# A change to a kernel

A Trainium2 kernel in raw Bass. Each change is traced through the code before it is run; then its result is given, and at the end why.

## The inputs

The reference program's inputs, by name, type and shape:

~~~text
x: float32 [3125, 128]
src: int32 [50000]
dst: int32 [50000]
edge_type_200: int32 [50000]
edge_type_8: int32 [50000]
edge_weight: float32 [50000]
node_type_8: int32 [3125]
L0_gnn_z: float32 [200, 128]
L0_gnn_Wc_w: float32 [256, 128]
L0_gnn_P_w: float32 [384, 128]
L0_gnn_y_w: float32 [128, 8]
L0_gnn_residual_weight: float32 [1]
L1_gnn_W: float32 [128, 128]
L1_gnn_att_src: float32 [4, 32]
L1_gnn_att_dst: float32 [4, 32]
L1_gnn_bias: float32 [128]
L1_gnn_gamma: float32 [128]
L1_gnn_beta: float32 [128]
L2_gnn_W: float32 [128, 128]
L2_gnn_a_src: float32 [1, 4, 32]
L2_gnn_a_dst: float32 [1, 4, 32]
L3_gnn_w_comp_k: float32 [8, 4]
L3_gnn_w_basis_k: float32 [4, 16384]
L3_gnn_w_comp_q: float32 [8, 4]
L3_gnn_w_basis_q: float32 [4, 16384]
L3_gnn_w_comp_v: float32 [8, 4]
L3_gnn_w_basis_v: float32 [4, 16384]
L3_gnn_w_comp_a: float32 [8, 4]
L3_gnn_w_basis_a: float32 [4, 16384]
L3_gnn_relation_pri: float32 [8, 8]
L3_gnn_relation_att: float32 [8, 8, 16, 16]
L3_gnn_relation_msg: float32 [8, 8, 16, 16]
L3_gnn_loop_weight: float32 [128, 128]
L3_gnn_bias: float32 [128]
~~~

## The kernel

This version passes the check below. Parts that the changes do not touch are left out, as marked.

~~~python
import numpy as np
import concourse.bass as bass
import concourse.mybir as mybir
from contextlib import ExitStack, contextmanager
F32 = mybir.dt.float32
BF16 = mybir.dt.bfloat16
I32 = mybir.dt.int32
ALU = mybir.AluOpType
ACT = mybir.ActivationFunctionType
AX = mybir.AxisListType
P = 128
N_NODES = 3125
N_EDGES = 50000
D = 128
WINDOWS = -(-N_NODES // P)
LAST_NODES = N_NODES - (WINDOWS - 1) * P
N_PAD = WINDOWS * P
EDGE_TILES = -(-N_EDGES // P)
GROUP = 4
RING = 4
USED_STEPS = EDGE_TILES + WINDOWS - 1
TRIPS = -(-USED_STEPS // (GROUP * RING))
# ... lines 23 to 28 stand in the diff
FULL_TILES = N_EDGES // P
TAIL = N_EDGES - FULL_TILES * P
LAST_ROWS = FULL_TILES - (IC - 1) * IP
# ... lines 32 to 34 left out
HALF_RELS = RELS // 2
TYPES = 8
BASES = 4
SLOPE = 0.2
GAT_ROW = D + 4
H8, H4 = 8, 4
# ... lines 41 to 45 left out
def unique(c, name):
    c.serial += 1
    return f"{name}_{c.serial}"
@contextmanager
def semaphore(nc, c, name):
    handle = nc.alloc_semaphore(unique(c, name))
    c.semaphores.append(handle)
    yield handle
# ... lines 54 to 58 left out
class Chain:
    def __init__(self, engine, sem):
        self.engine, self.sem, self.n = engine, sem, 0
    def __call__(self, instruction):
        self.n += 1
        instruction.then_inc(self.sem, 1)
        self.engine.wait_ge(self.sem, self.n)
def done(q):
    return q + 1 + RING
def before(q, ring=RING):
# ... lines 69 to 71 left out
def load_constants(nc, c, a):
    with semaphore(nc, c, "const_done") as const_done, semaphore(nc, c, "x_loaded") as x_loaded, \
            semaphore(nc, c, "vec_done") as vec_done, nc.sbuf_tensor(unique(c, "iota_i"), [P, 512], I32) as iota_i, \
            nc.sbuf_tensor(unique(c, "down_i"), [P, 2], I32) as down_i, nc.Block() as block:
        @block.gpsimd
        def _(pool):
            nc.gpsimd.memset(c.ident[:], 0.0).then_inc(const_done, 1)
            pool.wait_ge(const_done, 1)
            nc.gpsimd.affine_select(out=c.ident[:], in_=c.ident[:], compare_op=ALU.not_equal, fill=1.0, base=0,
                                    pattern=[[-1, P]], channel_multiplier=1).then_inc(const_done, 1)
            nc.gpsimd.iota(iota_i[:], pattern=[[1, 512]], base=0, channel_multiplier=0).then_inc(const_done, 1)
            nc.gpsimd.iota(down_i[:], pattern=[[HALF_RELS, 2]], base=0, channel_multiplier=1).then_inc(const_done, 1)
        @block.vector
        def _(dve):
            chain = Chain(dve, vec_done)
            chain(nc.vector.memset(c.x[:], 0.0))
            chain(nc.vector.memset(c.ones[:], 1.0))
            dve.wait_ge(const_done, 4)
            chain(nc.vector.tensor_copy(c.down[:], down_i[:]))
            chain(nc.vector.tensor_copy(c.ident_b[:], c.ident[:]))
            chain(nc.vector.tensor_copy(c.iota[:], iota_i[:]))
        @block.sync
        def _(sp):
            sp.wait_ge(vec_done, 1)
            whole = (WINDOWS - 1) * P
            sp.dma_start(c.x[:, 0:WINDOWS - 1, :], a["x"][0:whole, :].rearrange("(w n) d -> n w d", n=P)).then_inc(x_loaded, 16)
            sp.dma_start(c.x[0:LAST_NODES, WINDOWS - 1, :], a["x"][whole:N_NODES, :]).then_inc(x_loaded, 16)
            sp.wait_ge(x_loaded, 32)
def build_steps(nc, c, a):
    with ExitStack() as st:
        def sb(name, shape, dt=F32):
            return st.enter_context(nc.sbuf_tensor(unique(c, name), shape, dt))
# ... lines 104 to 110 left out
        after = sb("after", [IP, STEPS])
# ... lines 112 to 121 left out
        vec_done = st.enter_context(semaphore(nc, c, "vec_done"))
# ... lines 123 to 126 left out
        block = st.enter_context(nc.Block())
        sources = [(a["dst"], 0), (a["dst"], 1), (a["src"], 0), (a["edge_type_200"], 0), (a["edge_type_8"], 0)]
        @block.sync
        def _(sp):
            sp.wait_ge(cleared, 6)
            n = 0
            for k in range(6):
                source, off = (a["edge_weight"], 0) if k == 5 else sources[k]
                to = nat[:, 5] if k == 5 else nat_i[:, k]
                rows = (IC - 1) * IP
                sp.dma_start(to[:, 0:IC - 1, :],
                             source[off:off + rows * P].rearrange("(c p e) -> p c e", p=IP, e=P)).then_inc(loaded, 16)
                sp.dma_start(to[0:LAST_ROWS, IC - 1, :],
                             source[off + rows * P:off + FULL_TILES * P].rearrange("(p e) -> p e", e=P)).then_inc(loaded, 16)
# ... lines 141 to 145 left out
        def _(pool):
            nc.gpsimd.iota(tile_i[:], pattern=[[IP, IC]], base=0, channel_multiplier=1).then_inc(tiles_numbered, 1)
        @block.vector
        def _(dve):
# ... lines 150 to 191 left out
            dve.sem_inc(taken, 1)
# ... lines 193 to 212 left out
        def _(pe):
# ... lines 214 to 220 left out
            for k in range(NCH):
                for i in range(IC):
                    last = nc.tensor.matmul(c.banks[k // 4][0:CH, (k % 4) * P:(k % 4 + 1) * P],
                                            pick[:, i, k * CH:(k + 1) * CH], nat[:, 0, i, :],
                                            start=i == 0, stop=i == IC - 1)
            last.then_inc(by_chunk, 1)
            for k in range(2):
                for i in range(IC):
                    last = nc.tensor.matmul(c.banks[2 + k][0:H8, 0:STEPS], ends[:, k, i, :], pick[:, i, :],
# ... lines 230 to 239 stand in the diff
                for k in range(NCH):
                    last = nc.tensor.transpose(c.banks[b][0:CH, k * P:(k + 1) * P], source[:, k * CH:(k + 1) * CH], c.ident[:])
                last.then_inc(turned, 1)
        @block.vector
        def _(dve):
            nc.vector.memset(row_pad[:], -1.0).then_inc(copied, 1)
            for b in range(2):
                dve.wait_ge(turned, b + 1)
                nc.vector.tensor_copy(row_parts[:, b].rearrange("s k e -> s (k e)"), c.banks[b][0:CH, :]).then_inc(copied, 1)
        @block.sync
        def _(sp):
            sp.wait_ge(copied, 3)
# ... lines 252 to 258 stand in the diff
    chain(nc.vector.tensor_single_scalar(c.mean[:], c.mean[:], 1.0 / D, ALU.mult))
    chain(nc.vector.tensor_tensor(c.h[:], c.x[:], c.mean[:].unsqueeze(2).to_broadcast(wide), ALU.subtract))
    chain(nc.vector.tensor_tensor(c.wide_a[:], c.h[:], c.h[:], ALU.mult))
    chain(nc.vector.tensor_reduce(c.rstd[:], c.wide_a[:], AX.X, ALU.add))
# ... lines 263 to 265 left out
    chain(nc.vector.tensor_tensor(c.h[:], c.h[:], c.rstd[:].unsqueeze(2).to_broadcast(wide), ALU.mult))
    chain(nc.vector.tensor_single_scalar(c.h[:], c.h[:], 0.0, ALU.max))
def normalise(nc, c):
    with semaphore(nc, c, "stats_ready") as c.stats_ready, semaphore(nc, c, "root_ready") as c.root_ready, \
            semaphore(nc, c, "vec_done") as vec_done, nc.Block() as block:
        @block.vector
        def _(dve):
            layernorm(nc, c, Chain(dve, vec_done))
        @block.scalar
        def _(act):
            act.wait_ge(c.stats_ready, 1)
            nc.scalar.activation(c.rstd[:], c.rstd[:], ACT.Sqrt).then_inc(c.root_ready, 1)
def transpose_windows(nc, c, source, to):
    groups = -(-WINDOWS // 4)
    with semaphore(nc, c, "group_ready") as group_ready, semaphore(nc, c, "group_taken") as group_taken, nc.Block() as block:
        @block.tensor
        def _(pe):
            for g in range(groups):
                if g >= 4:
                    pe.wait_ge(group_taken, g - 3)
                for w in range(4 * g, min(4 * g + 4, WINDOWS)):
                    last = nc.tensor.transpose(c.banks[g % 4][:, (w % 4) * P:(w % 4 + 1) * P], source[:, w, :], c.ident[:])
                last.then_inc(group_ready, 1)
        @block.scalar
        def _(act):
            for g in range(groups):
                n = (min(4 * g + 4, WINDOWS) - 4 * g) * P
                act.wait_ge(group_ready, g + 1)
                nc.scalar.copy(to[:, 4 * g * P:4 * g * P + n], c.banks[g % 4][:, 0:n]).then_inc(group_taken, 1)
def project(nc, c, weights, width, to):
    with semaphore(nc, c, "window_ready") as window_ready, semaphore(nc, c, "window_taken") as window_taken, nc.Block() as block:
        @block.tensor
        def _(pe):
            for w in range(WINDOWS):
                if w >= 4:
                    pe.wait_ge(window_taken, w - 3)
                nc.tensor.matmul(c.banks[w % 4][:, 0:width], c.h_t[:, w * P:(w + 1) * P], weights,
                                 start=True, stop=True).then_inc(window_ready, 1)
        @block.scalar
        def _(act):
            for w in range(WINDOWS):
                act.wait_ge(window_ready, w + 1)
                nc.scalar.copy(to[:, w, 0:width], c.banks[w % 4][:, 0:width]).then_inc(window_taken, 1)
def split_three(nc, chain, value, parts, rest):
    chain(nc.vector.tensor_copy(parts[0], value))
    chain(nc.vector.tensor_tensor(rest, value, parts[0], ALU.subtract))
    chain(nc.vector.tensor_copy(parts[1], rest))
    chain(nc.vector.tensor_tensor(rest, rest, parts[1], ALU.subtract))
    chain(nc.vector.tensor_copy(parts[2], rest))
def edge_softmax(nc, c, heads):
    hd = heads
    with ExitStack() as st:
# ... lines 318 to 324 left out
        vec_done = st.enter_context(semaphore(nc, c, "vec_done"))
        turned = st.enter_context(semaphore(nc, c, "logits_turned"))
# ... lines 327 to 334 left out
        block = st.enter_context(nc.Block())
# ... lines 336 to 339 left out
        def _(pe):
            pe.wait_ge(masked, 1)
            for k in range(NCH):
# ... lines 343 to 346 left out
                last.then_inc(turned, 1)
# ... lines 348 to 367 left out
        def _(dve):
            chain = Chain(dve, vec_done)
            nc.vector.tensor_tensor(c.logits[:, 0:hd, :], c.logits[:, 0:hd, :],
                                    c.outside[:].unsqueeze(1).to_broadcast([P, hd, STEPS]), ALU.add).then_inc(masked, 1)
            for k in range(NCH):
                dve.wait_ge(turned, k + 1)
# ... lines 374 to 403 left out
            dve.sem_inc(maxima, 1)
# ... lines 405 to 410 left out
        def _(act):
            for h in range(hd):
                act.wait_ge(args, h + 1)
                nc.scalar.activation(c.shares[:, :, h], c.logits[:, h, :], ACT.Exp)
# ... lines 415 to 419 left out
    _, windows = nc.values_load_multi_w_load_instructions(
        c.window_i[0:1, bass.ds(q * GROUP, GROUP)], engines=[engine.engine], min_val=0, max_val=WINDOWS - 1,
        skip_runtime_bounds_check_because="build_steps clamps every window to 0..WINDOWS - 1")
    return windows
def pass_b(nc, c, heads):
    width = D + 2 * heads
    with ExitStack() as st:
        def sb(name, shape, dt=F32):
            return st.enter_context(nc.sbuf_tensor(unique(c, name), shape, dt))
# ... lines 429 to 432 left out
        parts = [sb(f"part{k}", [P, RING, GROUP, width], BF16) for k in range(3)]
# ... lines 434 to 447 left out
        block = st.enter_context(nc.Block())
# ... lines 449 to 451 left out
        def _(sp):
            with sp.Fori(0, TRIPS) as t:
                for g in range(RING):
                    q = t * RING + g
                    sp.wait_ge(weighted_ready, q + 1)
                    sp.dma_start(values[:, g].rearrange("p u d -> p (u d)"),
                                 c.stash[:, bass.ds(q * (GROUP * D), GROUP * D)]).then_inc(values_in[g], 16)
        @block.gpsimd
        def _(pool):
            pool.sem_inc(part2_ready, RING)
            with pool.Fori(0, TRIPS) as t:
                for g in range(RING):
                    q = t * RING + g
                    pool.wait_ge(part1_ready, done(q))
                    pool.sem_inc(issue, 1)
                    nc.gpsimd.tensor_tensor(parts[2][:, g], rest[:, g], parts[1][:, g], ALU.subtract).then_inc(part2_ready, 1)
# ... lines 468 to 543 left out
def attention(nc, c, heads, pass_a):
    with nc.sbuf_tensor(unique(c, c.layer + "_logits"), [P, heads, STEPS], F32) as c.logits:
        pass_a()
        with nc.sbuf_tensor(unique(c, c.layer + "_shares"), [P, STEPS, 2 * heads], F32) as c.shares:
# ... lines 548 to 556 left out
def compare_row(nc, c, to, row, half=0):
    return nc.vector.tensor_scalar(to, row, c.down[0:to.shape[0], half:half + 1], None, ALU.is_equal)
def pass_a_gat(nc, c, table, parts, weighted):
    with ExitStack() as st:
        def sb(name, shape, dt=F32):
            return st.enter_context(nc.sbuf_tensor(unique(c, name), shape, dt))
        rows = sb("rows", [P, RING, GROUP, GAT_ROW])
# ... lines 564 to 576 left out
        block = st.enter_context(nc.Block())
        @block.gpsimd
        def _(pool):
            with pool.Fori(0, TRIPS) as t:
                for g in range(RING):
# ... lines 582 to 585 left out
                    pool.sem_inc(issue, 1)
                    gather_group(nc, rows, g, table, idx, gathered[g])
        @block.sync
        def _(sp):
            for g in range(RING):
                sp.sem_inc(stored[g], 16)
            with sp.Fori(0, TRIPS) as t:
# ... lines 593 to 596 left out
                for g in range(RING):
                    q = t * RING + g
                    sp.wait_ge(gathered[g], t * (16 * GROUP) + 16 * GROUP)
                    sp.sem_inc(issue, 1)
                    sp.dma_start(c.stash[:, bass.ds(q * (GROUP * D), GROUP * D)].rearrange("p (u d) -> p u d", d=D),
                                 rows[:, g, :, 0:D]).then_inc(stored[g], 16)
# ... lines 603 to 605 left out
        def _(dve):
            for sem in (logits_out, onehot_ready, dst_summed):
                dve.sem_inc(sem, RING)
            nc.vector.tensor_copy(idx[:], c.idx_src[:, 0:RING * GROUP]).then_inc(idx_ready, RING)
            with dve.Fori(0, TRIPS) as t:
# ... lines 611 to 615 left out
                for g in range(RING):
# ... lines 617 to 621 left out
                    nc.vector.tensor_reduce(dst_term[:, g], c.banks[g][:, 0:GROUP * 3 * H4].rearrange("p (u k h) -> p u h k", k=3, h=H4),
                                            AX.X, ALU.add).then_inc(dst_summed, 1)
# ... lines 624 to 628 left out
        def _(pe):
            pe.sem_inc(fetched, RING)
# ... lines 631 to 641 left out
def pass_a_hgt(nc, c, table, parts):
    with ExitStack() as st:
        def sb(name, shape, dt=F32):
            return st.enter_context(nc.sbuf_tensor(unique(c, name), shape, dt))
        rows = sb("rows", [P, RING, GROUP, 2 * D])
# ... lines 647 to 649 left out
        product = sb("product", [P, 2, GROUP, D])
# ... lines 651 to 661 left out
        block = st.enter_context(nc.Block())
        @block.gpsimd
        def _(pool):
            with pool.Fori(0, TRIPS) as t:
                for g in range(RING):
# ... lines 667 to 670 left out
                    pool.sem_inc(issue, 1)
                    gather_group(nc, rows, g, table, idx, gathered[g])
        @block.sync
        def _(sp):
            for g in range(RING):
                sp.sem_inc(stored[g], 16)
            with sp.Fori(0, TRIPS) as t:
# ... lines 678 to 681 left out
                for g in range(RING):
                    q = t * RING + g
                    sp.wait_ge(gathered[g], t * (16 * GROUP) + 16 * GROUP)
                    sp.sem_inc(issue, 1)
                    sp.dma_start(c.stash[:, bass.ds(q * (GROUP * D), GROUP * D)].rearrange("p (u d) -> p u d", d=D),
                                 rows[:, g, :, D:2 * D]).then_inc(stored[g], 16)
# ... lines 688 to 690 left out
        def _(dve):
            for sem in (product_ready, scores_ready, scores_out, onehot_ready):
                dve.sem_inc(sem, RING)
            nc.vector.tensor_copy(idx[:], c.idx_typed[:, 0:RING * GROUP]).then_inc(idx_ready, RING)
            with dve.Fori(0, TRIPS) as t:
# ... lines 696 to 700 left out
                for g in range(RING):
# ... lines 702 to 712 left out
                    nc.vector.tensor_reduce(scores[:, g % 2].rearrange("p u h -> p (u h)"),
                                            product[:, g % 2].rearrange("p u (h k) -> p (u h) k", h=H8),
                                            AX.X, ALU.add).then_inc(scores_ready, 1)
# ... lines 716 to 719 left out
        def _(pe):
            pe.sem_inc(fetched, RING)
# ... lines 722 to 732 left out
def pass_a_relational(nc, c, table, z_parts, dst_parts, y_w, rel_count):
    with ExitStack() as st:
        def sb(name, shape, dt=F32):
            return st.enter_context(nc.sbuf_tensor(unique(c, name), shape, dt))
        rows = sb("rows", [P, RING, GROUP, 2 * D])
# ... lines 738 to 762 left out
        block = st.enter_context(nc.Block())
        pre_banks, value_banks, count_banks, logit_banks = (c.banks[k:k + 2] for k in (0, 2, 4, 6))
        @block.gpsimd
        def _(pool):
            with pool.Fori(0, TRIPS) as t:
                for g in range(RING):
# ... lines 769 to 772 left out
                    pool.sem_inc(issue, 1)
                    gather_group(nc, rows, g, table, idx, gathered[g])
        @block.sync
        def _(sp):
            for g in range(RING):
                sp.sem_inc(stored[g], 16)
            def load(q, g):
# ... lines 780 to 785 stand in the diff
                for g in range(RING):
                    q = t * RING + g
                    load(q + 2, (g + 2) % RING)
                    sp.wait_ge(values_ready, done(q))
                    sp.sem_inc(issue, 1)
# ... lines 791 to 797 left out
        def _(dve):
            nc.vector.memset(rel_count[:], 0.0).then_inc(cleared, 1)
            for sem in (values_ready, hots_ready, leaky_ready):
                dve.sem_inc(sem, RING)
            dve.sem_inc(added, 2 * GROUP)
# ... lines 803 to 844 left out
        def _(pe):
            for sem in (pre_ready, rel_values, counted, scored):
                pe.sem_inc(sem, RING)
# ... lines 848 to 883 left out
        def _(act):
            act.sem_inc(logits_out, RING)
            act.sem_inc(sloped_ready, RING)
            with act.Fori(0, TRIPS) as t:
                for g in range(RING):
# ... lines 889 to 893 left out
                    act.sem_inc(issue, 1)
                    nc.scalar.copy(c.logits[:, :, bass.ds(q * GROUP, GROUP)],
                                   logit_banks[g % 2][:, 0:GROUP * H8].rearrange("p (u h) -> p h u", h=H8)).then_inc(logits_out, 1)
def relation_sums(nc, c, rel_count, z_rows, to):
    with nc.sbuf_tensor(unique(c, "count_t"), [HALF_RELS, 2, 2, P], F32) as count_t, \
            semaphore(nc, c, "counts_turned") as turned, semaphore(nc, c, "counts_copied") as copied, \
# ... lines 900 to 904 left out
        def _(pe):
            def turn(w):
                if w >= 2:
                    pe.wait_ge(copied, w - 1)
# ... lines 909 to 911 left out
                last.then_inc(turned, 1)
            turn(0)
            for w in range(WINDOWS):
                if w + 1 < WINDOWS:
                    turn(w + 1)
                pe.wait_ge(copied, w + 1)
# ... lines 918 to 924 left out
        def _(act):
            for w in range(WINDOWS):
                act.wait_ge(turned, w + 1)
                if w >= 2:
                    act.wait_ge(window_ready, w - 1)
                nc.scalar.copy(count_t[:, w % 2].rearrange("p b n -> p (b n)"), turned_bank(w)).then_inc(copied, 1)
        @block.vector
        def _(dve):
            for w in range(WINDOWS):
                dve.wait_ge(window_ready, w + 1)
                nc.vector.tensor_copy(to[:, w, :], c.banks[4 + w % 4][:, 0:2 * D]).then_inc(window_taken, 1)
def layer0(nc, c, a):
    wide, per_head = [P, WINDOWS, D], [P, WINDOWS, H8, D // H8]
    normalise(nc, c)
    with ExitStack() as st:
        def sb(name, shape, dt=F32):
            return st.enter_context(nc.sbuf_tensor(unique(c, name), shape, dt))
# ... lines 942 to 945 left out
        with ExitStack() as inner:
            def sbi(name, shape, dt=F32):
                return inner.enter_context(nc.sbuf_tensor(unique(c, name), shape, dt))
            parts = [sbi(f"dst_part{k}", [P, WINDOWS, D], BF16) for k in range(3)]
            z_parts = [sbi(f"z_part{k}", [HALF_RELS, 2, 2 * D], BF16) for k in range(3)]
            with ExitStack() as pre:
# ... lines 952 to 959 left out
                with semaphore(nc, c, "weights_in") as weights_in, nc.Block() as block:
                    @block.sync
                    def _(sp):
                        for to, source in ((w_node[:, 0], a["L0_gnn_P_w"][D:2 * D, :]), (w_node[:, 1], a["L0_gnn_Wc_w"][0:D, :]),
                                           (w_node[:, 2], a["L0_gnn_P_w"][0:D, :]), (w_rel[:, 0], a["L0_gnn_P_w"][2 * D:3 * D, :]),
                                           (w_rel[:, 1], a["L0_gnn_Wc_w"][D:2 * D, :]), (y_w[:], a["L0_gnn_y_w"]),
                                           (z[:], a["L0_gnn_z"].rearrange("(b r) d -> r b d", b=2))):
                            sp.dma_start(to, source).then_inc(weights_in, 16)
                        sp.wait_ge(weights_in, 16 * 7)
                transpose_windows(nc, c, c.h, c.h_t)
                project(nc, c, w_node[:].rearrange("p k d -> p (k d)"), 3 * D, proj)
                with semaphore(nc, c, "z_turned") as z_turned, semaphore(nc, c, "z_t_ready") as z_t_ready, \
                        semaphore(nc, c, "z_projected") as z_projected, semaphore(nc, c, "z_rows_ready") as z_rows_ready, \
                        semaphore(nc, c, "vec_done") as vec_done, semaphore(nc, c, "tables_out") as tables_out, nc.Block() as block:
# ... lines 974 to 984 left out
                    def _(act):
                        act.wait_ge(z_turned, 1)
                        nc.scalar.copy(z_t[:], c.banks[0][:, 0:RELS]).then_inc(z_t_ready, 1)
                        act.wait_ge(z_projected, 1)
                        for b in range(2):
                            nc.scalar.copy(z_rows[:, b, 0:2 * D], c.banks[1 + b][0:100, 0:2 * D]).then_inc(z_rows_ready, 1)
                    @block.vector
                    def _(dve):
                        chain = Chain(dve, vec_done)
                        split_three(nc, chain, proj[:, :, 2 * D:3 * D], [p[:] for p in parts], c.wide_a[:])
                        dve.wait_ge(z_rows_ready, 2)
                        split_three(nc, chain, z_rows[:], [p[:] for p in z_parts],
                                    c.wide_a[0:HALF_RELS, 0:4, :].rearrange("p (b k) d -> p b (k d)", b=2))
                    @block.sync
                    def _(sp):
                        for k, (table, lo, hi) in enumerate(((c.rel_src_table, 0, 2 * D), (c.rel_dst_table, 2 * D, 3 * D))):
                            sp.dma_start(table.rearrange("(w n) d -> n w d", n=P), proj[:, :, lo:hi]).then_inc(tables_out, 16)
                        sp.wait_ge(tables_out, 32)
            attention(nc, c, H8, lambda: pass_a_relational(nc, c, c.rel_src_table, z_parts, parts, y_w[:], rel_count))
        with ExitStack() as fin:
# ... lines 1005 to 1014 left out
            with semaphore(nc, c, "terms_in") as terms_in, semaphore(nc, c, "vec_done") as vec_done, nc.Block() as block:
                @block.sync
                def _(sp):
                    sp.dma_start(src_terms[:], c.rel_src_table.rearrange("(w n) d -> n w d", n=P)).then_inc(terms_in, 16)
                    sp.dma_start(dst_term[:], c.rel_dst_table.rearrange("(w n) d -> n w d", n=P)).then_inc(terms_in, 16)
                    sp.dma_start(resid[:], a["L0_gnn_residual_weight"].partition_broadcast(P)).then_inc(terms_in, 16)
                    sp.wait_ge(terms_in, 48)
# ... lines 1022 to 1037 left out
            with semaphore(nc, c, "self_scored") as self_scored, semaphore(nc, c, "args_ready") as args_ready, \
                    semaphore(nc, c, "exps_ready") as exps_ready, semaphore(nc, c, "vec_done") as vec_done, nc.Block() as block:
# ... lines 1040 to 1042 left out
                def _(pe):
                    for w in range(WINDOWS):
                        last = nc.tensor.matmul(c.banks[0][:, w * H8:(w + 1) * H8], c.h_t[:, w * P:(w + 1) * P], y_w[:],
                                                start=True, stop=True)
                    last.then_inc(self_scored, 1)
                @block.scalar
                def _(act):
                    act.wait_ge(args_ready, 1)
                    nc.scalar.activation(f[:], f[:], ACT.Exp)
                    nc.scalar.activation(g[:], g[:], ACT.Exp).then_inc(exps_ready, 1)
                @block.vector
                def _(dve):
# ... lines 1055 to 1075 left out
                    out = c.wide_a
# ... lines 1077 to 1080 left out
                    chain(nc.vector.tensor_tensor(out[:], out[:], deg[:, :, 1:2].to_broadcast(wide), ALU.mult))
                    chain(nc.vector.tensor_tensor(out[:], out[:], c.h[:], ALU.add))
                    chain(nc.vector.tensor_tensor(c.x[:], c.x[:], out[:], ALU.add))
# ... lines 1084 to 1094 stand in the diff
                sp.dma_start(att[:, 0, :], att_src.partition_broadcast(P)).then_inc(weights_in, 16)
                sp.dma_start(att[:, 1, :], att_dst.partition_broadcast(P)).then_inc(weights_in, 16)
                sp.wait_ge(weights_in, 48)
            @block.tensor
            def _(pe):
                pe.wait_ge(weights_in, 48)
# ... lines 1101 to 1126 stand in the diff
        @block.vector
        def _(dve):
            chain = Chain(dve, vec_done)
            lg = c.logits[:, 0:H4, :]
            chain(nc.vector.scalar_tensor_tensor(lg, lg, SLOPE, lg, ALU.mult, ALU.max))
            if weighted:
                chain(nc.vector.tensor_tensor(lg, lg, c.weight[:].unsqueeze(1).to_broadcast([P, H4, STEPS]), ALU.mult))
def scale_heads(nc, chain, v, by, heads):
    v4 = v.rearrange("p w (h k) -> p w h k", h=heads)
    for w in range(WINDOWS):
        last = nc.vector.tensor_tensor(v4[:, w], v4[:, w],
                                       by[:, w, :].unsqueeze(2).to_broadcast([P, heads, D // heads]), ALU.mult)
    chain(last)
def layer1(nc, c, a):
    wide = [P, WINDOWS, D]
# ... lines 1142 to 1149 stand in the diff
        stat = sb("stat", [P, 2, D])
        c.h_t = sb("h_t", [D, N_PAD])
        c.acc = sb("acc", [P, WINDOWS, D + 2 * H4])
        gat_node_phase(nc, c, a["L1_gnn_W"], False, a["L1_gnn_att_src"].rearrange("h k -> (h k)"),
                       a["L1_gnn_att_dst"].rearrange("h k -> (h k)"), rows, a_dst, parts)
        attention(nc, c, H4, lambda: pass_a_gat(nc, c, c.gat_table, parts, weighted=False))
        with semaphore(nc, c, "vecs_in") as vecs_in, semaphore(nc, c, "args_ready") as args_ready, \
                semaphore(nc, c, "exps_ready") as exps_ready, semaphore(nc, c, "vec_done") as vec_done, \
                semaphore(nc, c, "sums_wanted") as sums_wanted, semaphore(nc, c, "sums_ready") as sums_ready, \
                semaphore(nc, c, "var_ready") as var_ready, semaphore(nc, c, "dev_ready") as dev_ready, nc.Block() as block:
# ... lines 1160 to 1162 left out
            def _(sp):
                for k, v in enumerate((a["L1_gnn_bias"], a["L1_gnn_gamma"], a["L1_gnn_beta"])):
                    sp.dma_start(vecs[:, k, :], v.partition_broadcast(P)).then_inc(vecs_in, 16)
                sp.wait_ge(vecs_in, 48)
# ... lines 1167 to 1181 left out
                nc.scalar.activation(stat[:, 1, :], stat[:, 1, :], ACT.Sqrt).then_inc(dev_ready, 1)
                act.wait_ge(args_ready, 2)
                nc.scalar.activation(c.h[:], c.h[:], ACT.Exp).then_inc(exps_ready, 1)
# ... lines 1185 to 1191 stand in the diff
                chain(nc.vector.tensor_tensor(top[:], m_e[:], self_e[:], ALU.max))
                chain(nc.vector.tensor_tensor(f[:], m_e[:], top[:], ALU.subtract))
                nc.vector.tensor_tensor(g[:], self_e[:], top[:], ALU.subtract).then_inc(args_ready, 1)
                dve.wait_ge(exps_ready, 1)
                chain(nc.vector.tensor_tensor(top[:], c.acc[:, :, D:D + H4], f[:], ALU.mult))
# ... lines 1197 to 1205 left out
                nc.vector.tensor_tensor(out[:], out[:], vecs[:, 0:1, :].to_broadcast(wide), ALU.add).then_inc(sums_wanted, 1)
# ... lines 1207 to 1216 left out
                chain(nc.vector.tensor_tensor(out[:], out[:], stat[:, 1:2, :].to_broadcast(wide), ALU.mult))
                chain(nc.vector.tensor_tensor(out[:], out[:], vecs[:, 2:3, :].to_broadcast(wide), ALU.add))
# ... lines 1219 to 1221 left out
                chain(nc.vector.scalar_tensor_tensor(c.x[:], c.h[:], -1.0, out[:], ALU.add, ALU.add))
def layer2(nc, c, a):
# ... lines 1224 to 1231 stand in the diff
        c.acc = sb("acc", [P, WINDOWS, D + 2 * H4])
        gat_node_phase(nc, c, a["L2_gnn_W"], True, a["L2_gnn_a_src"].rearrange("o h k -> (o h k)"),
                       a["L2_gnn_a_dst"].rearrange("o h k -> (o h k)"), rows, a_dst, parts)
        attention(nc, c, H4, lambda: pass_a_gat(nc, c, c.gat_table, parts, weighted=True))
        with semaphore(nc, c, "args_ready") as args_ready, semaphore(nc, c, "exps_ready") as exps_ready, \
                semaphore(nc, c, "vec_done") as vec_done, nc.Block() as block:
            @block.scalar
            def _(act):
                act.wait_ge(args_ready, 1)
                nc.scalar.activation(f[:], f[:], ACT.Exp).then_inc(exps_ready, 1)
# ... lines 1242 to 1262 left out
def typed_projections(nc, c, basis, coef, jobs):
    many = len(jobs)
    with semaphore(nc, c, "bases_projected") as projected, semaphore(nc, c, "base_added") as base_added, nc.Block() as block:
# ... lines 1266 to 1268 left out
        def _(pe):
            for w in range(WINDOWS):
                for m, (k, _to) in enumerate(jobs):
                    n = w * many + m
                    if n >= 8:
                        pe.wait_ge(base_added, after_base((n - 8) // many, BASES - 1, (n - 8) % many))
                    nc.tensor.matmul(c.banks[n % 8], c.h_t[:, w * P:(w + 1) * P], basis[:, k].rearrange("i b o -> i (b o)"),
                                     start=True, stop=True).then_inc(projected, 1)
# ... lines 1277 to 1290 left out
def layer3(nc, c, a):
    with ExitStack() as st:
        def sb(name, shape, dt=F32):
            return st.enter_context(nc.sbuf_tensor(unique(c, name), shape, dt))
# ... lines 1295 to 1301 left out
        with ExitStack() as inner:
            def sbi(name, shape, dt=F32):
                return inner.enter_context(nc.sbuf_tensor(unique(c, name), shape, dt))
            parts = [sbi(f"dst_part{k}", [P, WINDOWS, D], BF16) for k in range(3)]
            with ExitStack() as pre:
# ... lines 1307 to 1312 left out
                with ExitStack() as load:
# ... lines 1314 to 1319 left out
                    product = sbl("product", [P, WINDOWS, 4, BASES])
                    pri = sbl("pri", [P, TYPES, H8])
                    with semaphore(nc, c, "cleared") as cleared, semaphore(nc, c, "loaded") as loaded, \
                            semaphore(nc, c, "types_ready") as types_ready, semaphore(nc, c, "types_turned") as types_turned, \
                            semaphore(nc, c, "vec_done") as vec_done, nc.Block() as block:
# ... lines 1325 to 1350 left out
                        def _(pe):
                            pe.wait_ge(types_ready, 1)
                            nc.tensor.transpose(c.banks[0][:, 0:WINDOWS], type_row[:], c.ident[0:WINDOWS, 0:WINDOWS]).then_inc(types_turned, 1)
                        @block.vector
                        def _(dve):
# ... lines 1356 to 1363 left out
                            node_coefficients(nc, c, chain, comp, mask, product, coef)
                            chain(nc.vector.tensor_single_scalar(pri[:], pri[:], (D // H8) ** -0.5, ALU.mult))
                            for ty in range(TYPES):
                                b4 = blocks[0][:, ty, :].rearrange("p (h k) -> p h k", h=H8)
                                chain(nc.vector.tensor_tensor(b4, b4, pri[:, ty, :].unsqueeze(2).to_broadcast([P, H8, D // H8]),
                                                              ALU.mult))
# ... lines 1370 to 1384 stand in the diff
                        def _(pe):
                            for w in range(WINDOWS):
                                for q, (k, g) in enumerate(quads):
# ... lines 1388 to 1393 left out
                        def _(act):
                            for w in range(WINDOWS):
                                if w >= 2:
                                    act.wait_ge(rows_out[w % 2], 16 * (w // 2))
                                for g in range(2):
                                    act.wait_ge(half_ready, 4 * w + g + 1)
                                    nc.scalar.copy(ring[:, w % 2, 4 * g:4 * g + 4, 0, :],
                                                   c.banks[(w % 2) * 4 + g][:, :].rearrange("p (t d) -> p t d", t=4)
# ... lines 1402 to 1407 stand in the diff
                                for g in range(2):
                                    dve.wait_ge(half_ready, 4 * w + 2 + g + 1)
# ... lines 1410 to 1415 stand in the diff
                                sp.wait_ge(half_taken, 2 * w + 2)
                                sp.wait_ge(half_taken_dve, 2 * w + 2)
                                sp.dma_start(c.typed_table[w * P * TYPES:(w + 1) * P * TYPES, :].rearrange("(n t) d -> n (t d)", t=TYPES),
                                             ring[:, w % 2].rearrange("p t k d -> p (t k d)")).then_inc(rows_out[w % 2], 16)
                            sp.wait_ge(rows_out[0], 16 * ((WINDOWS + 1) // 2))
                            sp.wait_ge(rows_out[1], 16 * (WINDOWS // 2))
            c.acc = sbi("acc", [P, WINDOWS, D + 2 * H8])
            attention(nc, c, H8, lambda: pass_a_hgt(nc, c, c.typed_table, parts))
            with ExitStack() as fin:
                hgt_output(nc, c, fin, basis, coef, loop_w, bias)
def hgt_output(nc, c, fin, basis, coef, loop_w, bias):
# ... lines 1427 to 1429 left out
    with semaphore(nc, c, "vec_done") as vec_done, nc.Block() as block:
        @block.vector
        def _(dve):
            chain = Chain(dve, vec_done)
            chain(nc.vector.tensor_single_scalar(rden[:], c.acc[:, :, D:D + H8], 1e-30, ALU.max))
            chain(nc.vector.reciprocal(rden[:], rden[:]))
            scale_heads(nc, chain, c.acc[:, :, 0:D], rden, H8)
            chain(nc.vector.tensor_copy(c.h[:], c.acc[:, :, 0:D]))
    transpose_windows(nc, c, c.h, c.h_t)
    typed_projections(nc, c, basis, coef, [(3, c.wide_a)])
    with semaphore(nc, c, "vec_done") as vec_done, nc.Block() as block:
        @block.vector
        def _(dve):
            chain = Chain(dve, vec_done)
            o = c.wide_a
            chain(nc.vector.tensor_tensor(o[:], o[:], loop_term[:], ALU.add))
            chain(nc.vector.tensor_tensor(o[:], o[:], bias[:].unsqueeze(1).to_broadcast([P, WINDOWS, D]), ALU.add))
            chain(nc.vector.scalar_tensor_tensor(c.x[:], o[:], 0.0, c.x[:], ALU.max, ALU.add))
def store_output(nc, c, out):
    with semaphore(nc, c, "out_stored") as out_stored, nc.Block() as block:
        @block.sync
        def _(sp):
            whole = (WINDOWS - 1) * P
            sp.dma_start(out[0:whole, :].rearrange("(w n) d -> n w d", n=P), c.x[:, 0:WINDOWS - 1, :]).then_inc(out_stored, 16)
            sp.dma_start(out[whole:N_NODES, :], c.x[0:LAST_NODES, WINDOWS - 1, :]).then_inc(out_stored, 16)
            sp.wait_ge(out_stored, 32)
def build_program(nc, a, out, layers=4):
    c = State()
    with ExitStack() as st:
        def sb(name, shape, dt=F32):
            return st.enter_context(nc.sbuf_tensor(unique(c, name), shape, dt))
        c.psum = st.enter_context(nc.psum_tensor("psum", [P, 8, 512], F32))
        c.banks = [c.psum[:, k, :] for k in range(8)]
        c.x = sb("x_nodes", [P, WINDOWS, D])
        c.h = sb("h_nodes", [P, WINDOWS, D])
        c.wide_a = sb("wide_a", [P, WINDOWS, D])
# ... lines 1466 to 1480 left out
        c.border = sb("border", [CH, NCH, P + 1])
        c.not_first = sb("not_first", [CH, NCH, P])
        c.not_last = sb("not_last", [CH, NCH, P])
# ... lines 1484 to 1489 stand in the diff
        build_steps(nc, c, a)
        store_edge_rows(nc, c)
# ... lines 1492 to 1494 left out
        c.gat_table = nc.dram_tensor("gat_table", [N_PAD, GAT_ROW], F32, kind="Internal").ap()
# ... lines 1496 to 1518 left out
~~~

## The check

Each version is built for the chip and then run in the instruction-level simulator with its race detector on. The run must end, and the outputs must be finite and agree with the reference within bounds. A version can fail by a data race, a semaphore race, a deadlock, NaN or inf, wrong values, a read of memory that it has not written, or a refusal by the build. The simulator fills memory that was never written with NaN and refuses most reads of bytes that still belong to an earlier tile.

## Change 1, to the kernel above

~~~diff
--- before.py
+++ after.py
@@ -23,6 +23,7 @@
 STEPS = TRIPS * GROUP * RING
 CH = 104
 NCH = STEPS // CH
+SPLIT_WINDOWS = 3
 assert NCH * CH == STEPS
 IC = 4
 IP = 98
@@ -230,10 +231,8 @@
                                             start=i == 0, stop=i == IC - 1)
             last.then_inc(by_chunk, 1)
 def store_edge_rows(nc, c):
-    with nc.sbuf_tensor(unique(c, "row_parts"), [CH, 2, NCH, P], BF16) as row_parts, \
-            nc.sbuf_tensor(unique(c, "row_pad"), [2 * GROUP, P], BF16) as row_pad, \
-            semaphore(nc, c, "turned") as turned, semaphore(nc, c, "copied") as copied, \
-            semaphore(nc, c, "rows_out") as rows_out, nc.Block() as block:
+    row_parts, row_pad, rows_out = c.row_parts, c.row_pad, c.edge_rows_out
+    with semaphore(nc, c, "turned") as turned, semaphore(nc, c, "copied") as copied, nc.Block() as block:
         @block.tensor
         def _(pe):
             for b, source in enumerate((c.dst_local, c.relation)):
@@ -252,7 +251,6 @@
             for b, rows in enumerate((c.dst_rows, c.relation_rows)):
                 sp.dma_start(rows[0:STEPS * P].rearrange("(k s e) -> s k e", k=NCH, e=P), row_parts[:, b]).then_inc(rows_out, 16)
                 sp.dma_start(rows[STEPS * P:(STEPS + 2 * GROUP) * P].rearrange("(s e) -> s e", e=P), row_pad[:]).then_inc(rows_out, 16)
-            sp.wait_ge(rows_out, 64)
 def layernorm(nc, c, chain):
     wide = [P, WINDOWS, D]
     chain(nc.vector.tensor_reduce(c.mean[:], c.x[:], AX.X, ALU.add))
@@ -780,6 +778,7 @@
                 sp.wait_ge(hots_ready, before(q))
                 for b, source in enumerate((c.dst_rows, c.relation_rows)):
                     load_row(c, sp, edge_row[:, g, b], source, q).then_inc(row_in[g], 16)
+            sp.wait_ge(c.edge_rows_out, 64)
             load(0, 0)
             load(1, 1)
             with sp.Fori(0, TRIPS) as t:
@@ -1084,11 +1083,12 @@
 def gat_node_phase(nc, c, weights, transpose_weights, att_src, att_dst, rows, a_dst, parts):
     with ExitStack() as st:
         w_in = st.enter_context(nc.sbuf_tensor(unique(c, "w_in"), [D, D], F32))
-        w_use = st.enter_context(nc.sbuf_tensor(unique(c, "w_use"), [D, D], F32))
+        w_use = st.enter_context(nc.sbuf_tensor(unique(c, "w_use"), [D, D + 2 * H4], F32))
+        product = st.enter_context(nc.sbuf_tensor(unique(c, "product"), [D, 2, D], F32))
         att = st.enter_context(nc.sbuf_tensor(unique(c, "att"), [P, 2, D], F32))
         normalise(nc, c)
         with semaphore(nc, c, "weights_in") as weights_in, semaphore(nc, c, "w_turned") as w_turned, \
-                semaphore(nc, c, "w_done") as w_done, nc.Block() as block:
+                semaphore(nc, c, "vec_done") as vec_done, nc.Block() as block:
             @block.sync
             def _(sp):
                 sp.dma_start(w_in[:], weights).then_inc(weights_in, 16)
@@ -1101,26 +1101,21 @@
                 nc.tensor.transpose(c.banks[0][:, 0:D], w_in[:], c.ident[:]).then_inc(w_turned, 1)
             @block.vector
             def _(dve):
+                chain = Chain(dve, vec_done)
                 dve.wait_ge(w_turned, 1)
-                nc.vector.tensor_copy(w_use[:], c.banks[0][:, 0:D] if transpose_weights else w_in[:])
+                chain(nc.vector.tensor_copy(w_use[:, 0:D], c.banks[0][:, 0:D] if transpose_weights else w_in[:]))
+                chain(nc.vector.tensor_tensor(product[:], w_use[:, 0:D].unsqueeze(1).to_broadcast([D, 2, D]), att[:], ALU.mult))
+                nc.vector.tensor_reduce(w_use[:, D:D + 2 * H4], product[:].rearrange("p a (h k) -> p (a h) k", h=H4), AX.X, ALU.add)
         transpose_windows(nc, c, c.h, c.h_t)
-        project(nc, c, w_use[:], D, rows)
-        with semaphore(nc, c, "vec_done") as vec_done, semaphore(nc, c, "rows_ready") as rows_ready, \
-                semaphore(nc, c, "table_out") as table_out, nc.Block() as block:
+        project(nc, c, w_use[:], D + 2 * H4, rows)
+        with semaphore(nc, c, "vec_done") as vec_done, semaphore(nc, c, "table_out") as table_out, nc.Block() as block:
             @block.vector
             def _(dve):
-                chain = Chain(dve, vec_done)
-                for k, to in ((0, rows[:, :, D:D + H4]), (1, a_dst[:])):
-                    chain(nc.vector.tensor_tensor(c.wide_a[:], rows[:, :, 0:D],
-                                                  att[:, k:k + 1, :].to_broadcast([P, WINDOWS, D]), ALU.mult))
-                    chain(nc.vector.tensor_reduce(to, c.wide_a[:].rearrange("p w (h k) -> p w h k", h=H4), AX.X, ALU.add))
-                    if k == 0:
-                        dve.sem_inc(rows_ready, 1)
-                split_three(nc, chain, a_dst[:], [parts[:, :, k * H4:(k + 1) * H4] for k in range(3)], c.wide_a[:, :, 0:H4])
+                split_three(nc, Chain(dve, vec_done), a_dst, [parts[:, :, k * H4:(k + 1) * H4] for k in range(3)],
+                            c.wide_a[:, :, 0:H4])
             @block.sync
             def _(sp):
-                sp.wait_ge(rows_ready, 1)
-                sp.dma_start(c.gat_table.rearrange("(w n) d -> n w d", n=P), rows[:]).then_inc(table_out, 16)
+                sp.dma_start(c.gat_table.rearrange("(w n) d -> n w d", n=P), rows[:, :, 0:GAT_ROW]).then_inc(table_out, 16)
                 sp.wait_ge(table_out, 16)
 def gat_logits(nc, c, weighted):
     with semaphore(nc, c, "vec_done") as vec_done, nc.Block() as block:
@@ -1142,8 +1137,8 @@
     with ExitStack() as st:
         def sb(name, shape, dt=F32):
             return st.enter_context(nc.sbuf_tensor(unique(c, name), shape, dt))
-        rows = sb("gat_rows", [P, WINDOWS, GAT_ROW])
-        a_dst = sb("a_dst", [P, WINDOWS, H4])
+        rows = sb("gat_rows", [P, WINDOWS, GAT_ROW + H4])
+        a_dst = rows[:, :, GAT_ROW:GAT_ROW + H4]
         parts = sb("dst_parts", [P, WINDOWS, 3 * H4], BF16)
         small = [sb(f"small{k}", [P, WINDOWS, H4]) for k in range(5)]
         vecs = sb("vecs", [P, 3, D])
@@ -1185,7 +1180,7 @@
             @block.vector
             def _(dve):
                 chain = Chain(dve, vec_done)
-                chain(nc.vector.tensor_tensor(self_e[:], a_dst[:], rows[:, :, D:D + H4], ALU.add))
+                chain(nc.vector.tensor_tensor(self_e[:], a_dst, rows[:, :, D:D + H4], ALU.add))
                 chain(nc.vector.scalar_tensor_tensor(self_e[:], self_e[:], SLOPE, self_e[:], ALU.mult, ALU.max))
                 chain(nc.vector.tensor_scalar(m_e[:], c.acc[:, :, D:D + H4], 0.5, -BIG, ALU.is_lt, ALU.mult))
                 chain(nc.vector.tensor_tensor(m_e[:], m_e[:], c.acc[:, :, D + H4:D + 2 * H4], ALU.add))
@@ -1224,8 +1219,8 @@
     with ExitStack() as st:
         def sb(name, shape, dt=F32):
             return st.enter_context(nc.sbuf_tensor(unique(c, name), shape, dt))
-        rows = sb("gat_rows", [P, WINDOWS, GAT_ROW])
-        a_dst = sb("a_dst", [P, WINDOWS, H4])
+        rows = sb("gat_rows", [P, WINDOWS, GAT_ROW + H4])
+        a_dst = rows[:, :, GAT_ROW:GAT_ROW + H4]
         parts = sb("dst_parts", [P, WINDOWS, 3 * H4], BF16)
         f = sb("f", [P, WINDOWS, H4])
         c.h_t = sb("h_t", [D, N_PAD])
@@ -1370,15 +1365,12 @@
                 typed_projections(nc, c, basis, coef, [(0, keys), (1, values), (2, c.h)])
                 transpose_windows(nc, c, keys, k_t)
                 transpose_windows(nc, c, values, v_t)
-                with semaphore(nc, c, "vec_done") as vec_done, nc.Block() as block:
-                    @block.vector
-                    def _(dve):
-                        split_three(nc, Chain(dve, vec_done), c.h[:], [p[:] for p in parts], c.wide_a[:])
                 with ExitStack() as tab:
                     ring = tab.enter_context(nc.sbuf_tensor(unique(c, "ring"), [P, 2, TYPES, 2, D], F32))
                     with semaphore(nc, c, "half_ready") as half_ready, semaphore(nc, c, "half_taken") as half_taken, \
                             semaphore(nc, c, "half_taken_dve") as half_taken_dve, \
-                            semaphore(nc, c, "rows_out0") as rows_out0, semaphore(nc, c, "rows_out1") as rows_out1, nc.Block() as block:
+                            semaphore(nc, c, "rows_out0") as rows_out0, semaphore(nc, c, "rows_out1") as rows_out1, \
+                            semaphore(nc, c, "vec_done") as vec_done, nc.Block() as block:
                         rows_out = [rows_out0, rows_out1]
                         quads = [(k, g) for k in range(2) for g in range(2)]
                         @block.tensor
@@ -1402,6 +1394,7 @@
                                                    ).then_inc(half_taken, 1)
                         @block.vector
                         def _(dve):
+                            chain = Chain(dve, vec_done)
                             for w in range(WINDOWS):
                                 if w >= 2:
                                     dve.wait_ge(rows_out[w % 2], 16 * (w // 2))
@@ -1410,6 +1403,9 @@
                                     nc.vector.tensor_copy(ring[:, w % 2, 4 * g:4 * g + 4, 1, :],
                                                           c.banks[(w % 2) * 4 + 2 + g][:, :].rearrange("p (t d) -> p t d", t=4)
                                                           ).then_inc(half_taken_dve, 1)
+                                if g == 0 and w % SPLIT_WINDOWS == 0:
+                                    these = slice(w, min(w + SPLIT_WINDOWS, WINDOWS))
+                                    split_three(nc, chain, c.h[:, these, :], [p[:, these, :] for p in parts], c.wide_a[:, these, :])
                         @block.sync
                         def _(sp):
                             for w in range(WINDOWS):
@@ -1484,6 +1480,9 @@
         c.new_dst = sb("new_dst", [H8, STEPS + 1])
         c.stop_forward = sb("stop_forward", [H8, STEPS])
         c.stop_backward = sb("stop_backward", [H8, STEPS])
+        c.row_parts = sb("row_parts", [CH, 2, NCH, P], BF16)
+        c.row_pad = sb("row_pad", [2 * GROUP, P], BF16)
+        c.edge_rows_out = nc.alloc_semaphore("edge_rows_out")
         c.dst_rows = nc.dram_tensor("dst_rows", [(STEPS + 2 * GROUP) * P], BF16, kind="Internal").ap()
         c.relation_rows = nc.dram_tensor("relation_rows", [(STEPS + 2 * GROUP) * P], BF16, kind="Internal").ap()
         load_constants(nc, c, a)
~~~

### Trace

1. The diff, hunk by hunk.
 - Constants: adds `SPLIT_WINDOWS = 3`.
 - `store_edge_rows`: `row_parts`, `row_pad` and the row semaphore come from `c`, and `sp.wait_ge(rows_out, 64)` goes.
 - `pass_a_relational`: SP gains `sp.wait_ge(c.edge_rows_out, 64)` before `load(0, 0)`.
 - `gat_node_phase`: `w_use` widens to [128, 136], `product` [128, 2, 128] is new, and `w_done` is replaced by `vec_done`. The attention vectors fold into `w_use`, `project` takes width 136, and the table store slices `rows[:, :, 0:GAT_ROW]`.
 - `layer1` and `layer2`: `rows` is [P, 25, 136], `a_dst` is a view of columns 132 to 136, and `self_e` reads `a_dst`.
 - `layer3`: the block that split `c.h` into `parts` is removed. A `vec_done` chain and a conditional split enter the vector program of the table block.
 - `build_program`: allocates `c.row_parts`, `c.row_pad` and `c.edge_rows_out`.

2. Sizes. `EDGE_TILES` = 391, `WINDOWS` = 25, `USED_STEPS` = 415, `TRIPS` = 26, `STEPS` = 416, `NCH` = 4. `c.row_parts` holds 2·4·128·2 = 2048 bytes per partition and `c.row_pad` 256. `product` costs 1024 bytes and `w_use` 32 more, while `rows` gains 400 bytes and `a_dst` gives back 400. The growth is small and the total cannot be formed from the printed lines.

3. Edge rows in flight. Can the four DMAs still be running when their source or destination is reused? SP issues them after `sp.wait_ge(copied, 3)`, which covers the memset of `row_pad` and both copies of `row_parts`. The sources now live in the stack of `build_program`, so no later tile takes those bytes. Each DMA adds 16, so four give 64, and only the full count reaches 64. The Trainium skill's page "DMA: Bandwidth & Descriptors" says that two DMAs sharing a semaphore mix their counts below the full sum; here the only printed wait is for the complete sum. `load(0, 0)`, the first read of `c.dst_rows` in layer 0, follows that wait on SP. Later loads follow it in SP's program order. GAT and HGT run after that layer. The semaphore is not appended to `c.semaphores`; the lines that use that list are left out, and nothing printed clears it.

4. Weights of the GAT layers. PE waits for `weights_in` at 48, so `w_in` and both halves of `att` have landed when the transpose raises `w_turned` to 1. DVE waits for `w_turned` at 1, and this orders its read of `att` as well. `chain` brings `vec_done` to 1 after the copy into `w_use[:, 0:128]` and to 2 after `product`. Each read-after-write therefore has a wait, as the skill's page "VectorE: DVE Perf Modes" requires on one engine.

5. Shapes and algebra there. `product` viewed as `p (a h) k` is [128, 8, 32], and reduced over k it gives [128, 8] into `w_use[:, 128:136]`. Column D + h holds the sum over k of W[i, h·32 + k]·att_src[h, k], so `c.h @ w_use` gives the same logit terms as before in exact arithmetic. Columns 132 to 135 are the dst terms. The last reduce carries no increment, but its block ends before `project` starts in a later block, as the removed `tensor_copy` into `w_use` did without increment. That handover depends on the block boundary, which also orders the other phases of this kernel. Operands are fp32 in SBUF, with one PSUM input in the copy for the transposed case.

6. Projection and table. `project` writes `c.banks[w % 4][:, 0:136]`, 544 bytes in a 2048-byte bank. The ring waits are unchanged: at w = 4, `window_taken` must be 1; at w = 24 it must be 21. ACT copies 136 columns into `rows[:, w, 0:136]`, which fills `rows` completely, the `a_dst` view included. The next block has DVE reading columns 132 to 135 and the DMA reading 0 to 131, both reads of finished data. The table row is 132 wide on both sides. The lost `rows_ready` wait guarded a DVE write that no longer exists.

7. `a_dst` in `layer1` is an AP of [P, 25, 4]. `tensor_tensor(self_e[:], a_dst, rows[:, :, D:D + H4], ALU.add)` reads bytes that ACT wrote in `project`. `split_three` takes the same view as `value`, with `rest` = `c.wide_a[:, :, 0:4]`. This closes.

8. Layer 3: who writes `parts` now? The removed block held `split_three(..., c.h[:], [p[:] for p in parts], c.wide_a[:])`, the printed writer of all three tiles. The replacement stands under `if g == 0 and w % SPLIT_WINDOWS == 0:`. Its indentation decides the value of `g`. `for w` stands at 28 spaces, `if w >= 2:` and `for g in range(2):` at 32, the body `dve.wait_ge(half_ready, ...)` and `nc.vector.tensor_copy(ring...` at 36. The new `if` stands at 32 and `these = ...` at 36. It is therefore a sibling of `for g`, executed after that loop has ended.

9. Run by hand. w = 0: g takes 0, then 1, and the loop ends with g = 1; `1 == 0` is false, so nothing is emitted, although 0 % 3 = 0. w = 12: g is again 1 at the `if`, no split. w = 24: 24 % 3 = 0, g = 1, no split. The comprehension `quads = [(k, g) ...]` has its own scope and does not set `g` here. Over 25 windows `split_three` is called 0 times. `chain` is made and never used.

10. Can another line fill `parts`? In `layer3` they are made by `sbi(f"dst_part{k}", [P, WINDOWS, D], BF16)`, fresh tiles distinct from those of layer 0. The printed code otherwise only passes them to `pass_a_hgt(nc, c, c.typed_table, parts)`. Lines 1307 to 1363 are partly left out, but they precede the projection that produces `c.h`, and the block now removed was the writer of the split values. `pass_a_hgt` takes `parts` as its destination-node operand; its PE lines 722 to 732 are left out, yet the argument has no other purpose. Its first fetch reads bytes this layer never wrote: NaN fill where memory is fresh, or bytes belonging to an earlier layer's tile, which the simulator refuses.

11. The rest of the table block. The ring waits, `half_taken_dve` (2 per window) and the stores are unaffected by an empty branch, so no deadlock appears and the block ends. `c.h` and `c.wide_a` are simply not read there.

12. Weighing. The edge-row and GAT changes close by the wait for 64, the `w_turned` wait and the block order. The missing split is certain on every schedule, since it is settled while Python builds the program. It should be met as a read of unwritten or stale `parts` in layer 3's attention pass; NaN spreading onward would only be a consequence.

Verdict before the run: it reads memory that it has not written, or goes out of bounds (chance of passing: 4 in 100).

### Result

The version read memory that it had not written, or went out of bounds.

~~~text
RuntimeError: Attempt to read data for sbuf tensor dst_part0_382 (id: 172) accessed memory that's potentially conflicting with
  - h_t_288 (line 1221, 
~~~

## Trying a fix

Steps 8 to 10 found this fault. `dst_part0_382` is layer 3's first `parts` tile, never written; `h_t_288` is the older tile on its bytes, made at line 1221 by `layer2`'s `sb` helper. The message is cut there. The split needs a condition on `w` alone.

~~~diff
--- before.py
+++ after.py
@@ -1404,5 +1404,5 @@
                                                           c.banks[(w % 2) * 4 + 2 + g][:, :].rearrange("p (t d) -> p t d", t=4)
                                                           ).then_inc(half_taken_dve, 1)
-                                if g == 0 and w % SPLIT_WINDOWS == 0:
+                                if w % SPLIT_WINDOWS == 0:
                                     these = slice(w, min(w + SPLIT_WINDOWS, WINDOWS))
                                     split_three(nc, chain, c.h[:, these, :], [p[:, these, :] for p in parts], c.wide_a[:, these, :])
~~~

The split now runs at w = 0, 3, up to 24: nine calls whose slices cover all 25 windows once, eight of three windows and one of one. The chain reaches 45, each step waited for, and the block ends before the attention pass. The chain waits only for DVE's own steps, so no wait cycle arises. The removed block used `c.wide_a` as scratch at this stage too. What remains is a fault in left-out lines that the first one hid. Chance of passing: 91 in 100.

The patched version passed the check.

The run confirms that nine splits under `if w % SPLIT_WINDOWS == 0:` give the attention pass its `parts`, and no fault in left-out lines showed; the patched version was not run on a chip. The patch cures the fault and gives up no part of the change: the split still runs inside the table block. Indenting the old `if` into the `for g` loop would also emit it nine times, between the two ring copies. No hunk was tested alone.

## Why change 1 failed

The rule is that in the simulator most reads, this one included, need an earlier write of that tile: bytes left by another tile do not count. It comes from the message and from what "The check" says of the simulator. Before the change, a block of its own held `split_three` under no condition and ended before the table block and `pass_a_hgt`. A chip would be harmed too: by the code, the pass would take leftover bytes as destination values (not run).

The trace in hindsight. The forecast was right. Steps 8 and 9 decided it, and they hold. Step 10 left NaN fill or a refusal of stale bytes open; the message settles it as the latter. That step's reader rested on left-out lines of `pass_a_hgt`, so that PE is the reader remains likely only. Step 3 rested on unseen uses of `c.semaphores`, and step 2 formed no total; the failing version got as far as a simulator read, so space did not refuse it. The patched version passed with the edge-row and GAT changes of steps 3 to 7 in place, which closes those doubts for the simulator only.

To carry over. When a change removes a tile's only writer and moves the work under a condition inside another loop, evaluate the condition for each trip with the value the loop variable holds at that indentation, count how often the new writer is emitted, and check that its calls together write all the bytes that are read later.
